# A change to a kernel

A Trainium2 kernel in raw Bass. Each change is traced through the code before it is run; then its result is given, and at the end why.

## The inputs

From the reference program:

~~~python
kernel_name = 'mk_recurrent_d1_jaxref_r4_a2ee0a'
_drawn_inputs = setup_inputs
def setup_inputs(seed: int=0):
    np.random.seed(seed)
    _w = jnp.asarray
    def _L0_attn_setup():
        import math
        import jax, jax.numpy as jnp
        import numpy as np
        B, T, E = (2, 512, 1024)
        H, HKV = (32, 8)
        DH = E // H
        G = H // HKV
        ROPE_THETA = 500000.0
        ROPE_FACTOR = 32.0
        HI_FREQ_FACTOR = 4.0
        LO_FREQ_FACTOR = 1.0
        ORIG_CTX = 2048
        def _rope_cos_sin(t_len):
            inv_freq = 1.0 / ROPE_THETA ** (jnp.arange(0, DH, 2, dtype=jnp.float32) / DH)
            wavelen = 2.0 * math.pi / inv_freq
            cut_lo = ORIG_CTX / HI_FREQ_FACTOR
            cut_hi = ORIG_CTX / LO_FREQ_FACTOR
            inv_freq = jnp.where(wavelen > cut_hi, inv_freq / ROPE_FACTOR, inv_freq)
            smooth = (ORIG_CTX / wavelen - LO_FREQ_FACTOR) / (HI_FREQ_FACTOR - LO_FREQ_FACTOR)
            smoothed = (1.0 - smooth) * inv_freq / ROPE_FACTOR + smooth * inv_freq
            is_medium = ~(wavelen < cut_hi) & ~(wavelen > cut_lo)
            inv_freq = jnp.where(is_medium, smoothed, inv_freq)
            pos = jnp.arange(t_len, dtype=jnp.float32)
            freqs = pos[:, None] * inv_freq[None, :]
            emb = jnp.concatenate([freqs, freqs], axis=-1)
            return (jnp.cos(emb), jnp.sin(emb))
        def _rotate_half(x):
            x1, x2 = jnp.split(x, 2, axis=-1)
            return jnp.concatenate([-x2, x1], axis=-1)
        key = jax.random.key(seed)
        kx, kq, kk, kv, ko = jax.random.split(key, 5)
        w = lambda k, shape: jax.random.normal(k, shape, jnp.float32) * 0.02
        return {'x': jax.random.normal(kx, (B, T, E), jnp.float32), 'Wq': w(kq, (E, E)), 'Wk': w(kk, (HKV * DH, E)), 'Wv': w(kv, (HKV * DH, E)), 'Wo': w(ko, (E, E))}
    _L0_attn_in = _L0_attn_setup()
    def _L0_ffn_setup():
        import jax, jax.numpy as jnp
        import numpy as np
        B, S, K, N = (4, 512, 1024, 1024)
        key = jax.random.key(seed)
        k1, k2, k3, k4 = jax.random.split(key, 4)
        x = jax.random.normal(k1, (B, S, K), dtype=jnp.float32)
        qw = jax.random.randint(k2, (N, K), -128, 128, dtype=jnp.int32)
        sw = jax.random.uniform(k3, (), dtype=jnp.float32) * 0.02 + 0.001
        bias = jax.random.normal(k4, (N,), dtype=jnp.float32)
        return {'x': x, 'qw': qw, 'sw': sw, 'bias': bias}
    _L0_ffn_in = _L0_ffn_setup()
    _d = {'L0_attn_x': _L0_attn_in['x'], 'L0_attn_Wq': _L0_attn_in['Wq'], 'L0_attn_Wk': _L0_attn_in['Wk'], 'L0_attn_Wv': _L0_attn_in['Wv'], 'L0_attn_Wo': _L0_attn_in['Wo'], 'L0_ffn_qw': _L0_ffn_in['qw'], 'L0_ffn_sw': _L0_ffn_in['sw'], 'L0_ffn_bias': _L0_ffn_in['bias']}
    _x0 = _d['L0_attn_x']
    _d['L0_attn_x'] = jax.random.normal(jax.random.fold_in(jax.random.key(seed), 1), (2, 2048, 1024), dtype=_x0.dtype)
    del _x0
    return _d
def setup_inputs(seed=0):
    import zlib
    import numpy as np
    out = dict(_drawn_inputs(seed))
    spreads = {}
    factors = {'L0_ffn_bias': 3.946}
    for name, (base, spread) in spreads.items():
        noise = np.random.default_rng([zlib.crc32(name.encode()), seed]).standard_normal(out[name].shape)
        drawn = base * np.exp(spread * noise) if base else spread * noise
        out[name] = jnp.asarray(drawn.astype(out[name].dtype))
    for name, factor in factors.items():
        out[name] = (out[name] * factor).astype(out[name].dtype)
    return out
~~~

## The kernel

This version passes the check below. Parts that the changes do not touch are left out, as marked.

~~~python
from contextlib import ExitStack
import numpy as np
import concourse.bass as bass
from concourse import mybir
F32 = mybir.dt.float32
F16 = mybir.dt.float16
BF16 = mybir.dt.bfloat16
I32 = mybir.dt.int32
ALU = mybir.AluOpType
ACT = mybir.ActivationFunctionType
AX = mybir.AxisListType
P = 128
B, T, E = 2, 2048, 1024
H, HKV, DH = 32, 8, 32
G = H // HKV
KC = E // P
TB = 512
NTOK = B * T
NBLK = NTOK // TB
NQB = T // TB
TT = TB // P
NQKV = E + 2 * HKV * DH
QT = E // P
KT = HKV * DH // P
QK = QT + KT
# ... lines 26 to 49 left out
class Ring:
    def __init__(self, slots, n):
        self.slots, self.n = slots, n
    def slot(self, k):
        return k % self.n % self.slots
    def back(self, k):
        k %= self.n
        d = 1
        while (k - d) % self.n % self.slots != k % self.slots:
            d += 1
        return d
def build_constants(nc, c):
    ready = c["sem"]("constants_ready")
    with nc.Block() as block:
        @block.gpsimd
        def _(pool):
            n = 0
            for t in (c["ident16"], c["identb"], c["mask_qk"], c["mask_kq"]):
# ... lines 68 to 70 left out
            for t in (c["ident16"], c["identb"]):
# ... lines 72 to 79 left out
def prepare_weights(nc, c, tag, matrices, unit, inv):
    tiles = [(m, r) for m, (w, _, _, _) in enumerate(matrices) for r in range(w.shape[0] // P)]
    first = {}
    for n, (m, r) in enumerate(tiles):
        first.setdefault(m, n)
    NM, NT = len(matrices), len(tiles)
    with ExitStack() as stack:
        sb = lambda name, shape, dt: stack.enter_context(nc.sbuf_tensor(f"{name}_{tag}", shape, dt))
        sem = lambda name: stack.enter_context(nc.semaphore(f"{name}_{tag}"))
        raw = sb("raw", [P, NT, E], F32)
        high = sb("high", [P, 2, E], F16)
        rest = sb("rest", [P, 2, E], F16)
# ... lines 92 to 95 left out
        turned = [stack.enter_context(nc.psum_tensor(f"turned{i}_{tag}", [P, KC, P], F16)) for i in range(4)]
        loaded = [sem(f"loaded{m}") for m in range(NM)]
        chain, mmax_ready, gmax_ready, unit_ready = sem("chain"), sem("mmax_ready"), sem("gmax_ready"), sem("unit_ready")
        high_ready, rest_ready, turned_ready = sem("high_ready"), sem("rest_ready"), sem("turned_ready")
        high_out, rest_out = sem("high_out"), sem("rest_out")
        block = stack.enter_context(nc.Block())
        @block.sync
        def _(sp):
            for m, (w, _, _, _) in enumerate(matrices):
                k = w.shape[0] // P
                dst = raw[:, first[m]:first[m] + k, :]
                if w.dtype == I32:
                    dst = dst.bitcast(I32)
                sp.dma_start(dst, w.rearrange("(r p) k -> p r k", p=P)).then_inc(loaded[m], 16)
# ... lines 110 to 114 left out
        def _(dve):
            def evacuate(n):
                m, r = tiles[n]
                dst, col = matrices[m][2], matrices[m][3] + r * P
                dve.wait_ge(turned_ready, n + 1)
                nc.vector.tensor_copy(dst[:, 1, :, col:col + P],
                                      turned[2 * (n % 2) + 1][:, :, :]).then_inc(rest_out, 1)
            done = [0]
            def link(ins):
                done[0] += 1
                ins.then_inc(chain, 1)
                dve.wait_ge(chain, done[0])
            for n, (m, r) in enumerate(tiles):
# ... lines 128 to 133 left out
            for m in range(NM):
                k = matrices[m][0].shape[0] // P
                ins = nc.vector.reduce_max(mmax[:, m:m + 1], amax[:, first[m]:first[m] + k], AX.X)
                if m < NM - 1:
                    link(ins)
            ins.then_inc(mmax_ready, 1)
# ... lines 140 to 146 left out
            for n, (m, r) in enumerate(tiles):
# ... lines 148 to 157 left out
        def _(act):
            act.wait_ge(unit_ready, 1)
            for n in range(NT + 1):
# ... lines 161 to 167 left out
                if n >= 1:
                    m, r = tiles[n - 1]
                    dst, col = matrices[m][2], matrices[m][3] + r * P
                    act.wait_ge(turned_ready, n)
                    nc.scalar.activation(dst[:, 0, :, col:col + P], turned[2 * ((n - 1) % 2)][:, :, :],
                                         ACT.Copy).then_inc(high_out, 1)
        @block.tensor
        def _(pe):
            for n in range(NT):
                pe.wait_ge(high_ready, n + 1)
                pe.wait_ge(rest_ready, n + 1)
                if n >= 2:
                    pe.wait_ge(high_out, n - 1)
                    pe.wait_ge(rest_out, n - 1)
                for half, src in enumerate((high, rest)):
                    for k in range(KC):
# ... lines 184 to 194 stand in the diff
QS, VS, ZS = 4, 2, 4
def phase_a(nc, c, x, tables, q_dram, k_dram, v_dram, g_dram):
    wt, wf = c["w_qkv"], c["w_gate"]
    with ExitStack() as stack:
        sb = lambda name, shape, dt: stack.enter_context(nc.sbuf_tensor(name, shape, dt))
        sem = lambda name: stack.enter_context(nc.semaphore(name))
        xin = sb("xin", [P, TT, E], F32)
        xn = sb("xn", [P, E], F32)
        xhigh = sb("xhigh", [P, E], F16)
        xrest = sb("xrest", [P, E], F16)
        xt = sb("xt", [P, 2, 2, KC, TB], F16)
        stats = sb("stats", [P, 2, 6], F32)
        mv = sb("mv", [P, 2], F32)
        rstd = sb("rstd", [P, 1], F32)
        newton = sb("newton", [P, 1], F32)
        guess = sb("guess", [P, 1], I32)
# ... lines 211 to 214 left out
        pair = sb("pair", [P, QS, 2, TB], F16)
        vout = sb("vout", [P, VS, HKV * DH], F32)
        z = sb("z", [P, ZS, TB], F32)
        gout = sb("gout", [P, ZS, TB], F32)
        acc = [stack.enter_context(nc.psum_tensor(f"acc{i}", [P, TB], F32)) for i in range(ACC)]
        tp = [stack.enter_context(nc.psum_tensor(f"tp{i}", [P, KC, P], F16)) for i in range(2)]
        x_in = [sem(f"x_in{t}") for t in range(TT)]
        cs_in = [sem(f"cs_in{u}") for u in range(2)]
        a_chain = sem("a_chain")
        ln_done, high_done, rest_done, turn_done = sem("ln_done"), sem("high_done"), sem("rest_done"), sem("turn_done")
        high_out, rest_out = sem("high_out"), sem("rest_out")
        group_done, acc_out = sem("group_done"), sem("acc_out")
        pair_done = sem("pair_done")
        bias_done, gate_done = sem("bias_done"), sem("gate_done")
        pair_stored = [sem(f"pair_stored{s}") for s in range(QS)]
        v_stored = [sem(f"v_stored{s}") for s in range(VS)]
        g_stored = [sem(f"g_stored{s}") for s in range(ZS)]
        block = stack.enter_context(nc.Block())
        group = {s: n for n, s in enumerate([s for s in A_STEPS if s[0] in ("qk", "v", "gate")])}
        def over_blocks(eng, body):
            with eng.Fori(0, NBLK // 2 - 1) as i:
                body(i, 0, False)
                body(i, 1, False)
            body(NBLK // 2 - 1, 0, False)
            body(NBLK // 2 - 1, 1, True)
        def steps(last):
            return [s for s in A_STEPS if not (last and s[0] in ("ln", "split", "turn"))]
        passed = sem("passed_a")
        @block.sync
        def _(sp):
# ... lines 245 to 253 left out
            def body(i, u, last):
                nb = 2 * i + u
                if not last:
# ... lines 257 to 260 left out
                    sp.wait_ge(pair_done, nb * QK + 1)
                    sp.sem_inc(passed, 1)
                    load_tables(nb + 1, 1 - u)
                for s in steps(last):
                    kind, k = s
                    if kind == "qk":
                        n = u * QK + k
                        slot = n % QS
                        sp.wait_ge(pair_done, nb * QK + k + 2)
                        sp.sem_inc(passed, 1)
                        if k < QT:
                            dst = q_dram[k, :, :, bass.ds(nb * TB, TB)]
                        else:
                            dst = k_dram[k - QT, :, :, bass.ds(nb * TB, TB)]
                        sp.dma_start(dst, pair[:, slot, :, :]).then_inc(pair_stored[slot], 16)
# ... lines 276 to 281 left out
                    if kind == "gate":
# ... lines 283 to 286 left out
            over_blocks(sp, body)
            for s in range(QS):
                sp.wait_ge(pair_stored[s], 16 * (NBLK * QK // QS + 1))
# ... lines 290 to 294 left out
        def _(pool):
            def body(i, u, last):
                nb = 2 * i + u
                for k in range(2 * TT):
                    pool.wait_ge(acc_out, nb * GROUPS + group["gate", k] + 1 + ACC)
                    half = c["bias"][:, (k % 2) * TB:(k % 2 + 1) * TB]
                    nc.gpsimd.tensor_tensor(z[:, k % ZS, :], z[:, k % ZS, :], half, ALU.add).then_inc(bias_done, 1)
            over_blocks(pool, body)
        @block.vector
        def _(dve):
            swap = [(d + DH // 2) % DH for d in range(DH)]
            class Chain:
                base, n = 0, 0
                def link(self, ins):
                    self.n += 1
                    ins.then_inc(a_chain, 1)
# ... lines 311 to 313 left out
            def ln_step(nb, t):
# ... lines 315 to 323 left out
                for step in range(NEWTON):
# ... lines 325 to 340 left out
            def qk_step(i, u, k):
# ... lines 342 to 344 left out
                dve.wait_ge(acc_out, nb * GROUPS + group["qk", k] + 1 + ACC)
                src = qraw[:, k % 2, :]
                n = u * QK + k
                slot = n % QS
# ... lines 349 to 351 left out
                ins = nc.vector.tensor_tensor(qraw[:, k % 2, :], qcos[:, :], rot[:, :], ALU.add)
                ch.link(ins)
                dve.wait_ge(pair_stored[slot], 16 * (i * (2 * QK // QS) + n // QS + 1))
                ch.link(nc.vector.tensor_copy(pair[:, slot, 0, :], src))
                nc.vector.tensor_tensor(pair[:, slot, 1, :], src, pair[:, slot, 0, :],
                                        ALU.subtract).then_inc(pair_done, 1)
            LN_LINKS, QK_LINKS = 5 + 3 * NEWTON, 4
            for kind, t in A_FIRST:
                if kind == "ln":
                    ln_step(0, t)
                if kind == "split":
                    split_step(0, t)
                if kind == "turn":
                    turn_step(0, 0, t)
            FIRST_LINKS = ch.n
            BLOCK_LINKS = TT * LN_LINKS + QK * QK_LINKS
            def body(i, u, last):
                nb = 2 * i + u
                ch.base, ch.n = FIRST_LINKS + nb * BLOCK_LINKS, 0
                for kind, k in steps(last):
                    if kind == "ln":
                        ln_step(nb + 1, k)
                    if kind == "split":
                        split_step(nb + 1, k)
                    if kind == "turn":
                        turn_step(nb + 1, 1 - u, k)
                    if kind == "qk":
                        qk_step(i, u, k)
                assert last or ch.n == BLOCK_LINKS
            over_blocks(dve, body)
        @block.scalar
        def _(act):
# ... lines 384 to 393 left out
            for kind, t in A_FIRST:
                if kind == "ln":
                    ln_step(0, t)
                if kind == "turn":
                    turn_step(0, 0, t)
            def body(i, u, last):
# ... lines 400 to 404 left out
                for kind, k in steps(last):
                    if kind == "ln":
                        ln_step(nb + 1, k)
                    if kind == "turn":
                        turn_step(nb + 1, 1 - u, k)
                    if kind not in ("qk", "v", "gate"):
                        continue
                    g = group[kind, k]
                    bank = (u * GROUPS + g) % ACC
                    if kind == "gate":
                        act.wait_ge(gate_done, nb * 2 * TT + max(k - ZS + 2, 1))
                    act.wait_ge(group_done, nb * GROUPS + g + 1)
                    if kind == "qk":
                        act.wait_ge(pair_done, nb * QK + max(k, 1))
                        nc.scalar.activation(qraw[:, k % 2, :], acc[bank][:, :], ACT.Copy,
                                             scale=Q_DOWN).then_inc(acc_out, 1)
                    if kind == "v":
                        act.wait_ge(v_stored[k % VS], 16 * (nb * (TT // VS) + k // VS + 1))
                        nc.scalar.activation(vout[:, k % VS, :], acc[bank][:, 0:HKV * DH], ACT.Copy,
                                             scale=V_DOWN).then_inc(acc_out, 1)
                    if kind == "gate":
                        nc.scalar.activation(z[:, k % ZS, :], acc[bank][:, :], ACT.Copy,
# ... lines 427 to 431 left out
            over_blocks(act, body)
        @block.tensor
        def _(pe):
            def turn_step(nb, u, t):
# ... lines 436 to 439 left out
                for half, src in enumerate((xhigh, xrest)):
                    for k in range(KC):
                        last = nc.tensor.transpose(tp[half][:, k, :], src[:, k * P:(k + 1) * P], c["ident16"][:, :])
                last.then_inc(turn_done, 1)
            for kind, t in A_FIRST:
                if kind == "turn":
                    turn_step(0, 0, t)
            def products(out, pairs):
                order = [(a, b, k) for k in range(KC) for a, b in ((0, 0), (0, 1), (1, 0))]
                for n, (a, b, k) in enumerate(order):
                    lhsT, rhs = pairs(a, b, k)
                    last = nc.tensor.matmul(out, lhsT, rhs, start=(n == 0), stop=(n == len(order) - 1))
                last.then_inc(group_done, 1)
            def body(i, u, last):
# ... lines 454 to 456 left out
                for kind, k in steps(last):
                    if kind == "turn":
                        turn_step(nb + 1, 1 - u, k)
                    if kind not in ("qk", "v", "gate"):
                        continue
                    g = group[kind, k]
                    out = acc[(u * GROUPS + g) % ACC]
                    pe.wait_ge(acc_out, nb * GROUPS + g + 1)
                    if kind == "qk":
                        products(out[:, :], lambda a, b, j: (wt[:, a, j, k * P:(k + 1) * P], xt[:, u, b, j, :]))
                    if kind == "v":
                        products(out[:, 0:HKV * DH],
                                 lambda a, b, j: (xt[:, u, a, j, k * P:(k + 1) * P], wt[:, b, j, QK * P:NQKV]))
                    if kind == "gate":
                        t, half = k // 2, k % 2
# ... lines 472 to 524 stand in the diff
        sb = lambda name, shape, dt: stack.enter_context(nc.sbuf_tensor(name, shape, dt))
        sem = lambda name: stack.enter_context(nc.semaphore(name))
        ps = lambda name, shape, dt: stack.enter_context(nc.psum_tensor(name, shape, dt))
        qs = [sb(f"qs{u}", [P, G, T], F16) for u in range(NU)]
        ks = [sb(f"ks{u}", [P, T], F16) for u in range(NU)]
        vs = [sb(f"vs{u}", [P, NKT, DH], F32) for u in range(NU)]
        prob = sb("prob", [P, P_GEN, G, TB], F32)
        psum = sb("psum", [P, SUMS, G, TB], F32)
        mpart = sb("mpart", [P, G * TT, NQB], F32)
        mfull = sb("mfull", [P, G * TT], F32)
        mpair = sb("mpair", [P, G * TT, DH], F16)
        rden = sb("rden", [P, TB], F32)
        cval = sb("cval", [P, TB], F32)
        cpair = sb("cpair", [P, 2, 2, TB], F16)
        p_max = [ps(f"p_max{i}", [P, TB], F32) for i in range(S1_BANKS)]
# ... lines 540 to 557 stand in the diff
                    body(g, u, {kind: eng.snap((g * NU + u) * N[kind]) for kind in kinds}, False)
# ... lines 559 to 586 stand in the diff
                tok = slice(u * T, (u + 1) * T)
                for part, row in ((0, 0), (0, DH), (1, 2 * DH)):
                    sp.dma_start(qs[u][row:row + DH, :, :],
                                 q_dram[g, :, part, tok].rearrange("(h d) t -> d h t", h=G)).then_inc(group_in[u], 16)
                for part, row in ((0, 0), (1, DH), (0, 2 * DH)):
                    sp.dma_start(ks[u][row:row + DH, :], k_dram[g, :, part, tok]).then_inc(group_in[u], 16)
                sp.dma_start(vs[u][:, :, :], v_dram[g, :, u * NKT:(u + 1) * NKT, :]).then_inc(group_in[u], 16)
            for s in range(2):
                sp.sem_inc(ctx_stored[s], 16)
            for u in range(NU):
                load(0, u)
            def body(g, u, before, last):
                for qb in range(NQB):
                    sp.wait_ge(ctx_ready, before["norm"] + (qb + 1))
                    sp.sem_inc(passed, 1)
                    sp.dma_start(ctx_dram[g, :, :, u * T + qb * TB:u * T + (qb + 1) * TB],
# ... lines 603 to 605 left out
            over_groups(sp, ["norm"], body)
            for s in range(2):
                sp.wait_ge(ctx_stored[s], 16 * (HKV * NU * NQB // 2 + 1))
        @block.gpsimd
        def _(pool):
            nc.gpsimd.memset(mpair[:, :, :], 0.0).then_inc(init_done, 1)
            def body(g, u, before, last):
                k = 0
                for s in sched:
                    if s[0] != "sum" or not s[3]:
                        continue
                    _, qb, kt, _ = s
                    step = sum(TT * (q + 1) for q in range(qb)) + kt
                    for h in range(G):
                        pool.wait_ge(exp_done, before["score"] + (G * (step + 1) + h + 1 + S2_BANKS))
                        if h == 0:
                            pool.wait_ge(sums_done, before["sum"] + (sum_before(k) + 1))
                        nc.gpsimd.tensor_tensor(psum[:, k % SUMS, h, :], prob[:, step % P_GEN, h, :],
                                                prob[:, (step + 1) % P_GEN, h, :], ALU.add).then_inc(pair_added, 1)
                    k += 1
            def sum_before(k):
                if k < SUMS:
                    return 0
                return items["sum"].index(pairs[k - SUMS]) + 1
            over_groups(pool, ["score", "sum"], body)
        @block.scalar
        def _(act):
            act.sem_inc(exp_done, S2_BANKS)
            def body(g, u, before, last):
                for n, (_, qb, kt, h) in enumerate(items["score"]):
                    off = P * max(kt - TT * qb, 0)
                    act.wait_ge(scored, before["score"] + (n + 1))
                    if h == 0:
                        step = n // G
                        v_before, s_before = readers(step - P_GEN) if step >= P_GEN else (0, 0)
                        act.wait_ge(values_done, before["values"] + (v_before + 1))
                        act.wait_ge(sums_done, before["sum"] + (s_before + 1))
                    nc.scalar.activation(prob[:, n // G % P_GEN, h, off:TB], p_sc[sc_ring.slot(u * N["score"] + n)][:, off:TB],
                                         ACT.Exp, scale=c["exp_scale"][:, 0:1]).then_inc(exp_done, 1)
            def readers(step):
                _, qb, kt, _ = items["score"][step * G]
                v = items["values"].index(("values", qb, kt)) + 1
                key = ("sum", qb, kt, False) if kt >= TT * qb else ("sum", qb, kt - kt % 2, True)
                return v, items["sum"].index(key) + 1
            over_groups(act, ["score", "values", "sum"], body)
        @block.vector
        def _(dve):
            chain = {"base": 0, "n": 0}
            def link(ins):
                chain["n"] += 1
                ins.then_inc(b_chain, 1)
                dve.wait_ge(b_chain, chain["base"] + chain["n"])
            dve.sem_inc(max_taken, S1_BANKS)
            dve.sem_inc(norm_done, 1)
            for u in range(NU):
                nc.vector.memset(ks[u][3 * DH:P, :], M_UNIT).then_inc(init_done, 1)
# ... lines 662 to 693 stand in the diff
                    dve.wait_ge(values_done, before["values"] + (items["values"].index(("values", qb, TT * (qb + 1) - 1)) + 2))
                    dve.wait_ge(sums_done, before["sum"] + (max(i for i, x in enumerate(items["sum"]) if x[1] == qb) + 2))
                    link(nc.vector.reciprocal(rden[:, :], p_sum[:, :]))
                    ins = nc.vector.tensor_tensor(cval[:, :], p_val[:, :], rden[:, :], ALU.mult)
                    ins.then_inc(norm_done, 1)
                    dve.wait_ge(norm_done, before["norm"] + (qb + 2))
                    dve.wait_ge(ctx_stored[qb % 2], before["norm"] * 8 + 16 * (qb // 2 + 1))
                    link(nc.vector.tensor_copy(cpair[:, qb % 2, 0, :], cval[:, :]))
                    nc.vector.tensor_tensor(cpair[:, qb % 2, 1, :], cval[:, :], cpair[:, qb % 2, 0, :],
                                            ALU.subtract).then_inc(ctx_ready, 1)
            cnt = Count()
            for s in first:
                run(s, cnt, None, 0, False)
            first_links = chain["n"]
            LINKS = 3 * NQB + 2 * NQB
            def body(g, u, before, last):
                base = (g * NU + u) * LINKS + first_links
                chain["base"], chain["n"] = base if last or isinstance(g, int) else dve.snap(base), 0
                cnt = Count(before)
# ... lines 713 to 719 stand in the diff
            pe.sem_inc(sums_done, 1)
            pe.wait_ge(init_done, NU + 1)
# ... lines 722 to 735 stand in the diff
                                           ks[own][0:3 * DH, cb * TB:cb * TB + width], start=True, stop=not diagonal)
                    if diagonal:
# ... lines 738 to 762 stand in the diff
                        ins = nc.tensor.matmul(out[:, off:off + P], c["identb"][:, :], c["mask_kq"][:, :],
                                               start=False, stop=True)
                    ins.then_inc(scored, 1)
                if kind == "values":
                    _, qb, kt = s
                    off = P * max(kt - TT * qb, 0)
                    step = sum(TT * (q + 1) for q in range(qb)) + kt
                    if kt == 0:
                        pe.wait_ge(norm_done, before["norm"] + (qb + 1))
                    pe.wait_ge(exp_done, before["score"] + (G * (step + 1) + S2_BANKS))
                    for h in range(G):
                        ins = nc.tensor.matmul(p_val[h * DH:(h + 1) * DH, off:TB], vs[u][:, kt, :],
                                               prob[:, step % P_GEN, h, off:TB], start=(kt == 0),
                                               stop=(kt == TT * (qb + 1) - 1))
                    ins.then_inc(values_done, 1)
                if kind == "sum":
                    _, qb, kt, paired = s
                    off = P * max(kt - TT * qb, 0)
                    step = sum(TT * (q + 1) for q in range(qb)) + kt
                    mine = [x for x in items["sum"] if x[1] == qb]
                    if paired:
                        k = pairs.index(s)
                        pe.wait_ge(pair_added, before["pair"] * G + G * (k + 1))
                    for h in range(G):
                        src = psum[:, k % SUMS, h, :] if paired else prob[:, step % P_GEN, h, off:TB]
                        ins = nc.tensor.matmul(p_sum[h * DH:(h + 1) * DH, off:TB], c["ones"][:, :], src,
                                               start=(s == mine[0]), stop=(s == mine[-1]))
                    ins.then_inc(sums_done, 1)
            pe.wait_ge(group_in[0], 7 * 16)
            cnt = Count()
            for s in first:
# ... lines 794 to 802 stand in the diff
    wo = c["w_out"]
    HALVES = E // TB
    with ExitStack() as stack:
        sb = lambda name, shape, dt: stack.enter_context(nc.sbuf_tensor(name, shape, dt))
        sem = lambda name: stack.enter_context(nc.semaphore(name))
        cx = sb("cx", [P, 2, 2, HKV, TB], F16)
        xin = sb("x_again", [P, TT, E], F32)
        gin = sb("gin", [P, TT, E], F32)
        res = sb("res", [P, TT, E], F32)
        acc = [stack.enter_context(nc.psum_tensor(f"out_acc{i}", [P, TB], F32)) for i in range(ACC)]
        cx_in = [sem(f"cx_in{u}") for u in range(2)]
        xg_in = [sem(f"xg_in{t}") for t in range(TT)]
        stored = [sem(f"out_stored{t}") for t in range(TT)]
        group_done, gated, res_done = sem("c_group_done"), sem("gated"), sem("res_done")
        passed = sem("passed_c")
        block = stack.enter_context(nc.Block())
        PER = TT * HALVES
        def over_blocks(eng, body):
            with eng.Fori(0, NBLK // 2) as i:
                body(2 * i, i, 0)
                body(2 * i + 1, i, 1)
        @block.sync
        def _(sp):
            def body(nb, i, u):
# ... lines 827 to 832 left out
                for t in range(TT):
                    sp.wait_ge(res_done, nb * TT + t + 1)
                    sp.sem_inc(passed, 1)
                    rows = bass.ds(nb * TB + t * P, P)
                    sp.dma_start(xin[:, t, :], x[rows, :]).then_inc(xg_in[t], 16)
                    sp.dma_start(gin[:, t, :], g_dram[rows, :]).then_inc(xg_in[t], 16)
            over_blocks(sp, body)
        @block.tensor
        def _(pe):
            pe.sem_inc(group_done, PER + 1)
            def body(nb, i, u):
                pe.wait_ge(cx_in[u], 32 * (i + 1))
                for t in range(TT):
                    for half in range(HALVES):
                        n = t * HALVES + half
                        bank = acc[n % ACC]
                        pe.wait_ge(gated, nb * PER + n + 1)
                        order = [(a, b, g) for g in range(HKV) for a, b in ((0, 0), (0, 1), (1, 0))]
                        for m, (a, b, g) in enumerate(order):
                            ins = nc.tensor.matmul(bank[:, :], cx[:, u, a, g, t * P:(t + 1) * P],
                                                   wo[:, b, g, half * TB:(half + 1) * TB],
                                                   start=(m == 0), stop=(m == len(order) - 1))
                        ins.then_inc(group_done, 1)
            over_blocks(pe, body)
        @block.vector
        def _(dve):
            dve.sem_inc(gated, ACC)
            dve.sem_inc(res_done, TT)
            def body(nb, i, u):
# ... lines 862 to 873 left out
            over_blocks(dve, body)
        @block.scalar
        def _(act):
            for t in range(TT):
                act.sem_inc(stored[t], 16)
            def body(nb, i, u):
# ... lines 880 to 882 left out
            over_blocks(act, body)
            for t in range(TT):
                act.wait_ge(stored[t], 16 * NBLK + 16)
def program(nc, x, wq, wk, wv, wo, qw, sw, bias, tables, out):
    q_dram = nc.dram_tensor("q_pairs", [QT, P, 2, NTOK], F16, kind="Internal").ap()
    k_dram = nc.dram_tensor("k_pairs", [HKV, DH, 2, NTOK], F16, kind="Internal").ap()
    v_dram = nc.dram_tensor("v_tiles", [HKV, P, NTOK // P, DH], F32, kind="Internal").ap()
    g_dram = nc.dram_tensor("gate", [NTOK, E], F32, kind="Internal").ap()
    ctx_dram = nc.dram_tensor("context_pairs", [HKV, P, 2, NTOK], F16, kind="Internal").ap()
    with ExitStack() as stack:
        sb = lambda name, shape, dt: stack.enter_context(nc.sbuf_tensor(name, shape, dt))
        sem = lambda name: stack.enter_context(nc.semaphore(name))
        c = {"sem": sem}
        c["ident16"] = sb("ident16", [P, P], F16)
# ... lines 897 to 899 left out
        c["ones"] = sb("ones", [P, DH], F32)
# ... lines 901 to 905 left out
        with ExitStack() as early:
            esb = lambda name, shape, dt: early.enter_context(nc.sbuf_tensor(name, shape, dt))
            c["w_qkv"] = esb("w_qkv", [P, 2, KC, NQKV], F16)
            c["w_gate"] = esb("w_gate", [P, 2, KC, E], F16)
            prepare_weights(nc, c, "w", [(wq, False, c["w_qkv"], 0), (wk, False, c["w_qkv"], E),
                                         (wv, False, c["w_qkv"], E + HKV * DH), (qw, True, c["w_gate"], 0)],
                            unit[:, 0:4], inv[:, 0:4])
            c["bias"] = esb("bias", [P, E], F32)
            small_in, scales = sem("small_in"), sem("scales")
            with nc.Block() as block:
# ... lines 916 to 920 left out
                def _(dve):
# ... lines 922 to 925 left out
                    nc.vector.scalar_tensor_tensor(out=c["exp_scale"][:, :], in0=inv[:, 0:1],
                                                   scalar=float(DH ** -0.5 / (X_UP * Q_DOWN) ** 2), in1=inv[:, 1:2],
# ... lines 928 to 943 left out
def kernel(**inputs):
# ... lines 945 to 948 left out
    def add(name, a):
        a = np.ascontiguousarray(a)
        arrays[f"in_{name}"] = a
        args.append(nc.dram_tensor(f"in_{name}", a.shape, mybir.dt.from_np(a.dtype), kind="ExternalInput").ap())
# ... lines 953 to 959 left out
    args.append(nc.dram_tensor("out", [NTOK, E], F32, kind="ExternalOutput").ap())
# ... lines 961 to 963 left out
~~~

## The check

Each version is built for the chip and then run in the instruction-level simulator with its race detector on. The run must end, and the outputs must be finite and agree with the reference within bounds. A version can fail by a data race, a semaphore race, a deadlock, NaN or inf, wrong values, a read of memory that it has not written, or a refusal by the build. The simulator fills memory that was never written with NaN and refuses most reads of bytes that still belong to an earlier tile. The race detector takes semaphore waits and drains, with what follows from them, as order. Queue order serves between TensorE's matmuls and transposes, except in the row-tile case below; on another engine it does not order a compute instruction's write after an earlier compute instruction's read, whatever the distance. It also counts as data races, when nothing orders them, two engines on one PSUM bank and 32-partition quadrant, reads included; two matmuls from different row tiles of one tiling mode into one bank and quadrant; and two Pool instructions in which different Q7 cores both read or both write the same 16 partitions, the cores being counted from each operand's start partition. A wait on an engine's compute instruction covers its earlier compute instructions. Most reads of SBUF or PSUM bytes last written under another tensor's name are refused, padding included.

## Change 1, to the kernel above

~~~diff
--- before.py
+++ after.py
@@ -184,11 +184,10 @@
                         last = nc.tensor.transpose(turned[2 * (n % 2) + half][:, k, :], src[:, n % 2, k * P:(k + 1) * P],
                                                    c["ident16"][:, :])
                 last.then_inc(turned_ready, 1)
-A_STEPS = [("qk", 0), ("ln", 0), ("qk", 1), ("split", 0), ("qk", 2), ("turn", 0),
-           ("ln", 1), ("qk", 3), ("split", 1), ("qk", 4), ("turn", 1),
-           ("ln", 2), ("qk", 5), ("split", 2), ("qk", 6), ("turn", 2),
-           ("ln", 3), ("qk", 7), ("split", 3), ("qk", 8), ("turn", 3), ("qk", 9)]
-A_STEPS += [("v", t) for t in range(TT)] + [("gate", s) for s in range(2 * TT)]
+A_GROUPS = [("qk", k) for k in range(QK)] + [("v", t) for t in range(TT)] + [("gate", k) for k in range(2 * TT)]
+GAP = len(A_GROUPS) // TT
+AROUND = {GAP * t + lag: (kind, t) for t in range(TT) for kind, lag in (("ln", 0), ("split", 1), ("turn", 4))}
+A_STEPS = [s for g, step in enumerate(A_GROUPS) for s in ((AROUND[g], step) if g in AROUND else (step,))]
 A_FIRST = [(kind, t) for t in range(TT) for kind in ("ln", "split", "turn")]
 GROUPS = QK + TT + 2 * TT
 ACC = 4
@@ -472,53 +471,77 @@
                         products(out[:, :], lambda a, b, j: (xt[:, u, a, j, t * P:(t + 1) * P],
                                                              wf[:, b, j, half * TB:(half + 1) * TB]))
             over_blocks(pe, body)
-S1_BANKS, S2_BANKS = 2, 3
+S1_BANKS, S2_BANKS = 3, 3
 P_GEN = 4
 SUMS = 2
 NKT = T // P
 def max_tiles(qb):
     return [(h, t, c) for c in range(qb + 1) for h in range(G) for t in range(TT)]
+AHEAD = (0, 1)
+ROWS_LAG = 6
+def maxima_of(qbs):
+    out, due = [], []
+    for qb in qbs:
+        for n, m in enumerate(max_tiles(qb)):
+            if n == ROWS_LAG:
+                out += due
+                due = []
+            out.append(("max", qb, *m))
+        out += due + [("shift", qb)]
+        due = [("rows", qb, 0), ("rows", qb, 1)]
+    return out, due
+def ahead_stream():
+    out, due = maxima_of(AHEAD)
+    return out + due
 def group_schedule():
-    out = []
-    for qb in range(NQB):
-        nxt = (qb + 1) % NQB
+    steps = [(qb, kt) for qb in range(NQB) for kt in range(TT * (qb + 1))]
+    late = [qb for qb in range(NQB) if qb not in AHEAD]
+    own, due = maxima_of(late)
+    nxt, nxt_due = maxima_of(AHEAD)
+    turn = steps.index((NQB - 1, 0)) - 1
+    def pieces(xs, parts):
+        total, runs, n = sum(x[0] == "max" for x in xs), [[] for _ in range(parts)], 0
+        for x in xs:
+            runs[min(n * parts // total, parts - 1)].append(x)
+            n += x[0] == "max"
+        return runs
+    SPOTS = 5
+    spots = pieces(own, SPOTS * turn)
+    spots += [due] + [[] for _ in range(SPOTS - 1)]
+    spots += pieces(nxt, SPOTS * (len(steps) - turn - 2)) + [nxt_due] + [[] for _ in range(SPOTS - 1)]
+    out, finishing = [], []
+    for step, (qb, kt) in enumerate(steps):
         full = TT * qb
-        nkt = full + TT
-        maxima = [("max", nxt, *m) for m in max_tiles(nxt)]
-        early = nkt - 1
-        sums = []
-        for kt in range(nkt):
-            mine = maxima[len(maxima) * kt // early:len(maxima) * (kt + 1) // early] if kt < early else []
-            quarter = [mine[len(mine) * j // G:len(mine) * (j + 1) // G] for j in range(G)]
-            for h in range(G):
-                out.append(("score", qb, kt, h))
-                out += quarter[h]
-                if h == 1:
-                    if kt > 0:
-                        out.append(("values", qb, kt - 1))
-                        if kt - 1 >= full:
-                            sums.append(("sum", qb, kt - 1, False))
-                    if kt >= 4 and kt % 2 == 0 and kt - 4 < full:
-                        sums.append(("sum", qb, kt - 4, True))
-                    out += sums
-                    sums = []
-                if h == 2 and kt == nkt - 1:
-                    out.append(("rows", nxt, 0))
-                if h == 3 and kt == nkt - 1:
-                    out.append(("rows", nxt, 1))
-            if kt == early - 1:
-                out.append(("shift", nxt))
-        out.append(("values", qb, nkt - 1))
-        done = {s[2] for s in out if s[0] == "sum" and s[1] == qb and s[3]}
-        out += [("sum", qb, k, True) for k in range(0, full, 2) if k not in done]
-        out.append(("sum", qb, nkt - 1, False))
-        out.append(("norm", qb))
-    return out
+        last = kt == full + TT - 1
+        m = iter(spots[SPOTS * step:SPOTS * (step + 1)])
+        out += next(m)
+        out.append(("score", qb, kt, 0))
+        out.append(("score", qb, kt, 1))
+        out += next(m)
+        if kt > 0:
+            out.append(("values", qb, kt - 1))
+        else:
+            out += finishing
+        out += next(m)
+        out.append(("score", qb, kt, 2))
+        out.append(("score", qb, kt, 3))
+        out += next(m)
+        if kt >= 4 and kt % 2 == 0 and kt - 4 < full:
+            out.append(("sum", qb, kt - 4, True))
+        if kt - 1 >= full:
+            out.append(("sum", qb, kt - 1, False))
+        out += next(m)
+        if last:
+            done = [s[2] for s in out if s[0] == "sum" and s[1] == qb and s[3]]
+            finishing = [("values", qb, kt)]
+            finishing += [("sum", qb, k, True) for k in range(0, full, 2) if k not in done]
+            finishing += [("sum", qb, kt, False), ("norm", qb)]
+    return out + finishing
 def phase_b(nc, c, q_dram, k_dram, v_dram, ctx_dram):
     sched = group_schedule()
     NU = B
-    items = {kind: [s for s in sched if s[0] == kind] for kind in
-             ("max", "shift", "rows", "score", "values", "sum", "norm")}
+    items = {kind: [s for s in sched if s[0] == kind] for kind in ("shift", "score", "values", "sum", "norm")}
+    items["bank"] = [s for s in sched if s[0] in ("max", "rows")]
     pairs = items["pair"] = [s for s in items["sum"] if s[3]]
     N = {kind: len(v) for kind, v in items.items()}
     with ExitStack() as stack:
@@ -540,18 +563,21 @@
         p_sc = [ps(f"p_sc{i}", [P, TB], F32) for i in range(S2_BANKS)]
         p_val = ps("p_val", [P, TB], F32)
         p_sum = ps("p_sum", [P, TB], F32)
-        p_row = ps("p_row", [P, G * TT // 2, P], F16)
         group_in = [sem(f"group_in{u}") for u in range(NU)]
         init_done = sem("init_done")
         max_scored, max_taken = sem("max_scored"), sem("max_taken")
-        shift_ready, rows_turned, rows_ready = sem("shift_ready"), sem("rows_turned"), sem("rows_ready")
+        shift_ready = sem("shift_ready")
         scored, exp_done = sem("scored"), sem("exp_done")
         values_done, pair_added, sums_done, norm_done = sem("values_done"), sem("pair_added"), sem("sums_done"), sem("norm_done")
         b_chain, ctx_ready, passed = sem("b_chain"), sem("ctx_ready"), sem("passed_b")
         ctx_stored = [sem(f"ctx_stored{s}") for s in range(2)]
         block = stack.enter_context(nc.Block())
         sc_ring = Ring(S2_BANKS, NU * N["score"])
-        mx_ring = Ring(S1_BANKS, NU * N["max"])
+        mx_ring = Ring(S1_BANKS, NU * N["bank"])
+        first = ahead_stream()
+        LEAD = {"bank": sum(s[0] in ("max", "rows") for s in first), "shift": len(AHEAD)}
+        def rows_view(bank):
+            return p_max[bank][3 * DH:P, :].bitcast(F16).rearrange("p (j q) -> p j q", q=P)
         def over_groups(eng, kinds, body):
             with eng.Fori(0, HKV - 1) as g:
                 for u in range(NU):
@@ -559,28 +585,24 @@
             for u in range(NU):
                 body(HKV - 1, u, {kind: ((HKV - 1) * NU + u) * N[kind] for kind in kinds}, u == NU - 1)
         def schedule(last):
-            return [s for s in sched if not (last and s[0] in ("max", "shift", "rows") and s[1] == 0)]
-        first = [("max", 0, *m) for m in max_tiles(0)] + [("shift", 0), ("rows", 0, 0), ("rows", 0, 1)]
-        def lead(kind):
-            return sum(1 for s in first if s[0] == kind)
+            return [s for s in sched if not (last and s[0] in ("max", "shift", "rows") and s[1] in AHEAD)]
         class Count:
             def __init__(self, before=None):
-                self.done = dict.fromkeys(N, 0)
+                self.bank = self.shift = 0
                 self.before = before
-            def next(self, kind):
-                k = self.done[kind]
-                self.done[kind] += 1
-                if self.before is None:
-                    return k, k
-                return self.before[kind] + (k + lead(kind)), k + lead(kind)
-            def so_far(self, kind):
-                n = self.done[kind]
-                return n if self.before is None else self.before[kind] + (n + lead(kind))
-        def shifts(cnt, r):
-            n = (cnt.done["rows"] + 1 - r % 2) // 2 if r == 0 else cnt.done["rows"] // 2
-            return n if cnt.before is None else cnt.before["shift"] + (n + lead("shift"))
+            def next_bank(self):
+                k = self.bank
+                self.bank += 1
+                return (k, k) if self.before is None else (self.before["bank"] + (k + LEAD["bank"]), k + LEAD["bank"])
+            def banks(self):
+                return self.bank if self.before is None else self.before["bank"] + (self.bank + LEAD["bank"])
+            def shifts(self):
+                return self.shift if self.before is None else self.before["shift"] + (self.shift + LEAD["shift"])
+        def rows_at(qb, r):
+            own = [s for s in first if s[0] in ("max", "rows")] + items["bank"]
+            return own.index(("rows", qb, r)) + 1
         def owner(s, u):
-            return 1 - u if s[1] == 0 and s[0] in ("max", "rows") else u
+            return 1 - u if s[1] in AHEAD else u
         @block.sync
         def _(sp):
             def load(g, u):
@@ -662,32 +684,29 @@
             dve.wait_ge(init_done, NU + 1)
             def run(s, cnt, g, u, last):
                 kind = s[0]
+                if kind in ("max", "rows"):
+                    m, k = cnt.next_bank()
+                    bank = mx_ring.slot(k if g is None else u * N["bank"] + k)
+                    dve.wait_ge(max_scored, m + 1)
                 if kind == "max":
                     _, qb, h, t, cb = s
-                    m, k = cnt.next(kind)
                     width = TB if cb < qb else P * (t + 1)
-                    bank = mx_ring.slot(u * N["max"] + k if g is not None else k)
-                    dve.wait_ge(max_scored, m + 1)
                     nc.vector.reduce_max(mpart[:, h * TT + t, cb:cb + 1], p_max[bank][:, 0:width],
                                          AX.X).then_inc(max_taken, 1)
                 if kind == "shift":
                     qb = s[1]
-                    m, _ = cnt.next(kind)
-                    dve.wait_ge(max_taken, cnt.so_far("max") + S1_BANKS)
+                    dve.wait_ge(max_taken, cnt.banks() + S1_BANKS)
                     link(nc.vector.reduce_max(mfull[:, :], mpart[:, :, 0:qb + 1], AX.X))
                     link(nc.vector.tensor_scalar(mfull[:, :], mfull[:, :], -1.0 / M_UNIT, None, ALU.mult))
-                    dve.wait_ge(rows_turned, 2 * m)
                     link(nc.vector.tensor_copy(mpair[:, :, 0], mfull[:, :]))
                     nc.vector.tensor_tensor(mpair[:, :, 1], mfull[:, :], mpair[:, :, 0],
                                             ALU.subtract).then_inc(shift_ready, 1)
+                    cnt.shift += 1
                 if kind == "rows":
                     _, qb, r = s
-                    m, _ = cnt.next(kind)
-                    dve.wait_ge(rows_turned, m + 1)
-                    dst = qs[u if g is None else owner(s, u)][3 * DH:P, 2 * r:2 * r + 2, qb * TB:(qb + 1) * TB]
-                    nc.vector.tensor_copy(dst,
-                                          p_row[3 * DH:P, :, :].rearrange("p (h t) q -> p h (t q)", h=2)
-                                          ).then_inc(rows_ready, 1)
+                    dst = qs[0 if g is None else owner(s, u)][3 * DH:P, 2 * r:2 * r + 2, qb * TB:(qb + 1) * TB]
+                    nc.vector.tensor_copy(dst, rows_view(bank).rearrange("p (h t) q -> p h (t q)", h=2)
+                                          ).then_inc(max_taken, 1)
                 if kind == "norm":
                     qb = s[1]
                     before = cnt.before
@@ -713,7 +732,7 @@
                 for s in schedule(last):
                     run(s, cnt, g, u, last)
                 assert last or chain["n"] == LINKS
-            over_groups(dve, ["max", "shift", "rows", "values", "sum", "norm"], body)
+            over_groups(dve, ["bank", "shift", "values", "sum", "norm"], body)
         @block.tensor
         def _(pe):
             pe.sem_inc(values_done, 1)
@@ -722,14 +741,15 @@
             def run(s, cnt, g, u):
                 kind = s[0]
                 before = cnt.before
-                own = u if g is None else owner(s, u)
+                if kind in ("max", "rows"):
+                    own = 0 if g is None else owner(s, u)
+                    m, k = cnt.next_bank()
+                    k = k if g is None else u * N["bank"] + k
+                    out = p_max[mx_ring.slot(k)]
                 if kind == "max":
                     _, qb, h, t, cb = s
-                    m, k = cnt.next(kind)
                     diagonal = cb == qb
                     width = P * (t + 1) if diagonal else TB
-                    k = k if g is None else u * N["max"] + k
-                    out = p_max[mx_ring.slot(k)]
                     pe.wait_ge(max_taken, m + (1 + S1_BANKS - mx_ring.back(k)))
                     q0 = qb * TB + t * P
                     ins = nc.tensor.matmul(out[:, 0:width], qs[own][0:3 * DH, h, q0:q0 + P],
@@ -738,25 +758,26 @@
                         ins = nc.tensor.matmul(out[:, width - P:width], c["identb"][:, :], c["mask_qk"][:, :],
                                                start=False, stop=True)
                     ins.then_inc(max_scored, 1)
+                if kind == "shift":
+                    cnt.shift += 1
                 if kind == "rows":
                     _, qb, r = s
-                    m, _ = cnt.next(kind)
-                    pe.wait_ge(shift_ready, shifts(cnt, r))
-                    pe.wait_ge(rows_ready, m)
+                    pe.wait_ge(shift_ready, cnt.shifts())
+                    pe.wait_ge(max_taken, m + (1 + S1_BANKS - mx_ring.back(k)))
                     for j in range(G * TT // 2):
-                        ins = nc.tensor.transpose(p_row[3 * DH:P, j, :], mpair[:, r * (G * TT // 2) + j, :],
-                                                  c["ident16"][:, :])
-                    ins.then_inc(rows_turned, 1)
+                        ins = nc.tensor.transpose(rows_view(mx_ring.slot(k))[:, j, :],
+                                                  mpair[:, r * (G * TT // 2) + j, :], c["ident16"][:, :])
+                    ins.then_inc(max_scored, 1)
                 if kind == "score":
                     _, qb, kt, h = s
-                    m, k = cnt.next(kind)
-                    k = u * N["score"] + k
+                    n = items["score"].index(s)
+                    k = u * N["score"] + n
                     off = P * max(kt - TT * qb, 0)
                     diagonal = kt >= TT * qb
                     out = p_sc[sc_ring.slot(k)]
-                    pe.wait_ge(exp_done, m + (1 + S2_BANKS - sc_ring.back(k)))
+                    pe.wait_ge(exp_done, before["score"] + (n + 1 + S2_BANKS - sc_ring.back(k)))
                     if kt == 0:
-                        pe.wait_ge(rows_ready, before["rows"] + (2 * qb + 1 + h // 2))
+                        pe.wait_ge(max_taken, before["bank"] + (rows_at(qb, h // 2) + S1_BANKS))
                     ins = nc.tensor.matmul(out[:, off:TB], ks[u][:, kt * P:(kt + 1) * P],
                                            qs[u][:, h, qb * TB + off:(qb + 1) * TB], start=True, stop=not diagonal)
                     if diagonal:
@@ -794,9 +815,11 @@
                 run(s, cnt, None, 0)
             def body(g, u, before, last):
                 cnt = Count(before)
+                fetched = False
                 for s in schedule(last):
-                    if s[0] == "max" and s[1] == 0 and cnt.done["max"] == N["max"] - len(max_tiles(0)):
+                    if s[0] == "max" and s[1] in AHEAD and not fetched:
                         pe.wait_ge(group_in[1 - u], 7 * 16 * (g + 1 + u))
+                        fetched = True
                     run(s, cnt, g, u)
             over_groups(pe, list(N), body)
 def phase_c(nc, c, x, g_dram, ctx_dram, out):
~~~

### Trace

1. The hunks, in order.
 - `A_STEPS`: rebuilt from `A_GROUPS`, `GAP`, `AROUND`; moves ln/split/turn among 22 groups (xin, xn, xhigh, xrest, xt, tp).
 - `S1_BANKS` goes 2 to 3; `group_schedule` is rewritten with `AHEAD`, `maxima_of`, `pieces`; the order of max, shift, rows, score, values, sum and norm changes in phase B, on PE and DVE.
 - `items`: max and rows merge into kind "bank".
 - `p_row`, `rows_turned` and `rows_ready` are gone; rows use `p_max` through `rows_view`; `mx_ring` counts banks; new `LEAD`, `first`.
 - `Count` and `owner` are rewritten; `rows_at` is new.
 - DVE `run`: rows wait on max_scored and increment max_taken; shift loses its rows_turned wait.
 - PE `run`: rows wait on max_taken; score indexes n directly and waits max_taken for rows.
 - PE body: `fetched` replaces the count test before the group_in wait.

2. Phase A order. `GAP` = 22 // 4 = 5, so `AROUND` has ln at 0, 5, 10, 15, split at 1, 6, 11, 16, turn at 4, 9, 14, 19. The sequence is ln0 qk0 split0 qk1 qk2 qk3 turn0 qk4 ln1 ... turn3 gate5 gate6 gate7. The group numbers stay qk 0–9, v 10–13, gate 14–21. Could qk1, qk2, qk3 back to back on DVE race over `qcos` and `rot`? Their last read is the add, and `ch.link(ins)` waits for it. `qraw[:, k % 2, :]` is rewritten by ACT only after `act.wait_ge(pair_done, nb * QK + max(k, 1))`. For the overwrite of xn by ln1, turn0 stands between, as before. The ln, split and turn helpers themselves are largely left out; the printed lines show no fault here.

3. PSUM space in phase B: 3 p_max + 3 p_sc + p_val + p_sum = 8 banks of 2 KiB. The Trainium skill's PSUM page gives 8 banks per partition, so it fits exactly.

4. Bank counting. `first` holds 16 + 32 max and 4 rows, so LEAD bank = 52. The late part holds 48 + 64 max and 4 rows = 116, so N["bank"] = 168 and the ring length is 336, a multiple of 3, making `back` always 3. The wait is max_taken >= m + 1 with 3 given at the start, so items up to m - 3 must be taken: correct. Body b's early items are global b*168 + 0..51, which is what `rows_at` returns for qb 0 and 1; qb 2 and 3 follow from 52. Consistent.

5. Spots. `turn` = 24 - 1 = 23. 115 + 5 + 75 + 5 = 200 spots, 5 for each of 40 steps. The ("rows", 2, ·) items come with n = 54, part 54*115//112 = 55, step 11, before score (2,0) at step 12. The ("rows", 3, ·) items lie at step 23, before step 24. Good.

6. Does mpair lose protection with `dve.wait_ge(rows_turned, 2 * m)` removed? Rows of the previous shift always precede the next shift in the stream, and DVE's own `dve.wait_ge(max_scored, m + 1)` for those rows saw the transposes complete. Closed there.

7. Is the transpose output legal? `p_max[bank][3 * DH:P, :].bitcast(F16)` is 32 x 1024 F16, viewed as 8 x 128. The input mpair is F16 too, and unit-step runs of 128 are even and word aligned. The next max begins with `start=True`. The bank's earlier reader is covered by the max_taken wait. Closed.

8. The new score/sum order against the prob ring. In each step the order is now score 0, score 1, values kt-1 (or `finishing`), score 2, score 3, and only then `out.append(("sum", qb, kt - 4, True))`. The removed code put sums under `if h == 1:`, before scores 2 and 3. Does ACT need that sum before the fourth score can run?
 - ACT, at h == 0 of step s: `readers(step - P_GEN)` with P_GEN = 4, then `act.wait_ge(sums_done, before["sum"] + (s_before + 1))`.
 - PE, at score n: `pe.wait_ge(exp_done, before["score"] + (n + 1 + S2_BANKS - sc_ring.back(k)))` with three banks.

9. First trips, g = 0, u = 0, all before = 0. Steps 0–3 are qb 0. Sums (0,0), (0,1), (0,2) are issued at steps 1, 2, 3, and (0,3) in `finishing` at step 4. That is four sums, so sums_done = 1 + 4 = 5.
 Steps 4–7 are (1,0) to (1,3): kt < 4 and kt - 1 < full = 4, so no further sum. ACT's waits there are for steps 0–3: sums index 0..3, s_before up to 4, wait up to 5. Step 7 needs ("sum", 0, 3, False), issued at step 4: satisfied.

10. Step 8 is (1,4). ACT item n = 32, h = 0: `readers(4)` looks at (1,0). kt = 0 < TT*qb = 4, so key = ("sum", 1, 0, True), index 4 in `items["sum"]`, s_before = 5. ACT waits sums_done >= 6; the value is 5.
 That sum is issued by PE at step 8 (kt = 4, even, kt - 4 = 0 < 4), after score (1,4,3).
 PE reaches score (1,4,3), n = 35. back(35) is 3 (35 % 3 = 2, 32 % 3 = 2), so the wait is exp_done >= 36. exp_done starts at 3, and exps 0..31 bring it to 35. The 36th comes from exp 32, which is (1,4,0), the instruction ACT is holding.

11. Could something else raise either count? sums_done is raised only by `pe.sem_inc(sums_done, 1)` and by `ins.then_inc(sums_done, 1)` in the sum branch, one per sum. exp_done is raised only by `act.sem_inc(exp_done, S2_BANKS)` and by each exp. PE takes its instructions in program order, so the sum cannot pass the waiting score. Pool can finish pair (1,0), since exps of steps 4 and 5 are done, but raises only pair_added. The ring closes: PE on ACT, ACT on PE. In the removed order the sum stood after score h = 1, n = 33, which needed only exp 30, so the ring was open.

12. The remaining places. The group_in wait: u = 0 waits 112*(g+1) on unit 1, u = 1 waits 112*(g+2) on unit 0, before the first max of the next unit; right. `schedule(last)` drops only AHEAD items; right. `owner` gives 1 - u for them; right.

13. Weighing. No build refusal or race is shown in the printed lines. The stall at step 8 of the first phase B body depends on no timing: score (1,4,3) needs exp (1,4,0), which needs a sum queued behind that score. The forecast is a hang there, before any output is written.

Verdict before the run: it deadlocks (chance of passing: 3 in 100).

### Result

The version deadlocked.

~~~text
DeadlockException: Deadlock detected!
simulate(): machine quiescent with 11 timeline(s) still parked — deadlock:
  Core 0: ACT waits for PE, PE waits for ACT.
  The program has branches, so an instruction said to be still to come may never run.
  Core 0: ACT is stuck at I-8663 (Activation, kernel.py:665): sums_done (Sem155) is 5 and must be >= 6. PE I-18182 (Matmult, kernel.py:809) adds 1 on each pass of its loop, and PE is stuck in that loop at I-18815; 111 more instructions would add to it.
  Core 0: PE is stuck at I-18815 (Matmult, kernel.py:781): exp_done (Sem152) is 35 and must be >= 36. ACT I-8295 (Activation, kernel.py:665) adds 1 on each pass of its loop, and ACT is stuck in that loop at I-8663; 639 more instructions would add to it.
  Core 0: SP is stuck at I-6734 (EventSemaphore, just before kernel.py:624): ctx_ready (Sem158) is 1 and must be >= 2. DVE I-13591 (TensorTensor, kernel.py:721) adds 1 on each pass of its loop, and DVE is stuck in that loop at I-13759; 15 more instructions would add to it.
  Core 0: PL is stuck at I-29663 (FusedRegOps, just before kernel.py:645): exp_done (Sem152) is 35 
~~~

## Trying a fix

Steps 10 and 11 found this ring: ACT at 5 of 6 on sums_done, PE at 35 of 36 on exp_done. A repair must issue each step's sums before its fourth score; moving scores 2 and 3 below both sum lines does this and keeps the spots.

~~~diff
--- before.py
+++ after.py
@@ -524,11 +524,11 @@
             out += finishing
         out += next(m)
-        out.append(("score", qb, kt, 2))
-        out.append(("score", qb, kt, 3))
-        out += next(m)
         if kt >= 4 and kt % 2 == 0 and kt - 4 < full:
             out.append(("sum", qb, kt - 4, True))
         if kt - 1 >= full:
             out.append(("sum", qb, kt - 1, False))
+        out += next(m)
+        out.append(("score", qb, kt, 2))
+        out.append(("score", qb, kt, 3))
         out += next(m)
         if last:
~~~

The sum for (1,0) now follows score (1,4,1), n = 33, which needs only exp 30; Pool needs exps through step 5. The sum then frees exp 32 before score 35 asks for it. Item counts, the five spots and the values-before-sum order stay, so `norm_done` still guards `p_sum`. The remaining risk is a fault later in phase B or in left-out lines that the stall hid; the printed counts show none. Chance of passing: 88 in 100.

The patched version passed the check.

The pass confirms the cure: paired sums now precede the fourth score; the patched version was not run on a chip. It gives up the sums' place after scores 2 and 3. "A repair must issue each step's sums before its fourth score" is too strong: unpaired sums could stay, and ACT could instead wait on `pair_added` for paired slots, since that sum reads `psum`. Phase A's hunk was not tested alone.

## Why change 1 failed

The rule comes from the code: PE and ACT each take their instructions in order, so a wait must not count something queued behind an instruction that needs the waiter. Before the change the paired sum stood ahead of scores 2 and 3, and nothing in front of it needed the held exp.

A chip would hang too: the waits are real semaphore waits, and the Trainium skill's page on hangs lists unsatisfiable waits as a cause.

The trace in hindsight. Steps 8 to 11 decided it and hold. Step 11's figure for score n = 33 in the old order, exp 30, recounts correctly. It leaves out values (1,3), which stood between that score and the sum and waits for exp 31; that is still short of exp 32, so its conclusion holds.



Step 2 rested on left-out lines: the wait inside `link`, the initial `pair_done` and the ln, split and turn helpers. The failing run settles little of the rest of phase B, since it stopped in the first body. The patched version keeps that schedule except that the sums and scores 2 and 3 change places around the fourth spot, whose items now follow the sums and precede those scores; its pass clears those doubts in the simulator for that order.

To carry over. When a schedule is reordered, recheck each engine's slot-reuse wait: if it counts a consumer that now stands behind later producers on another queue, compare how far those producers run ahead with the ring's depth. Check also whether the wait names the true reader of the slot or a later step.
